# A change to a kernel

A Trainium2 kernel in raw Bass. Each change is traced through the code before it is run; then its result is given, and at the end why.

## The inputs

From the reference program:

~~~python
kernel_name = 'mk_seq_preln_d2_jaxref_r4_7ef2dd'
~~~

The reference program's inputs, by name, type and shape:

~~~text
L0_attn_x: float32 [16, 512, 256]
L0_attn_w_lhs: float32 [1, 1, 256]
L0_attn_w_rhs: float32 [1, 1, 256]
L0_ffn_kernel: bfloat16 [256, 256]
L0_ffn_input_scale: float32 [1]
L0_ffn_kernel_scale: float32 [1]
L0_ffn_bias: bfloat16 [256]
L1_attn_norm_w: float32 [256]
L1_attn_norm_b: float32 [256]
L1_attn_in_proj_w: float32 [1024, 256]
L1_attn_in_proj_b: float32 [1024]
L1_attn_conv_w: float32 [512, 1, 4]
L1_attn_conv_b: float32 [512]
L1_attn_x_proj_w: float32 [32, 512]
L1_attn_x_proj_b: float32 [32]
L1_attn_dt_proj_w: float32 [512, 512]
L1_attn_dt_proj_b: float32 [512]
L1_attn_A_log: float32 [512, 16]
L1_attn_D_param: float32 [512]
L1_attn_out_proj_w: float32 [256, 512]
L1_attn_out_proj_b: float32 [256]
L1_ffn_gate_w: float32 [8, 256]
L1_ffn_experts_gate_up: float32 [8, 704, 256]
L1_ffn_experts_down: float32 [8, 256, 352]
L1_ffn_shared_gate_w: float32 [704, 256]
L1_ffn_shared_up_w: float32 [704, 256]
L1_ffn_shared_down_w: float32 [256, 704]
L1_ffn_shared_expert_gate_w: float32 [1, 256]
~~~

## The kernel

This version passes the check below. Parts that the changes do not touch are left out, as marked.

~~~python
import concourse.bass as bass
from concourse import mybir
from contextlib import ExitStack
NB, T, D = 16, 512, 256
P = 128
TT = T // P
DC = D // P
DI = 512
MC = DI // P
NS = 16
TAPS = 4
E, I, SI = 8, 352, 704
NT = NB * TT
SLOTS_T = NT * 2 + E
# ... lines 15 to 20 stand in the diff
u32 = mybir.dt.uint32
ALU = mybir.AluOpType
ACT = mybir.ActivationFunctionType
AX = mybir.AxisListType
class Banks:
    def __init__(self, tensors, full):
        self.tensors, self.full = tensors, full
        self.fills, self.last = [0] * len(full), [None] * len(full)
# ... lines 29 to 32 left out
        self.last[bank] = name
    def may_fill(self, eng, name, b, done, before):
        bank, _, last, _ = self.uses[name]
        if last:
            for sem, i in self.uses[last][3]:
                done(eng, sem, b, i)
        else:
            for sem, _ in self.uses[self.last[bank]][3]:
                before(eng, sem, b)
    def filled(self, eng, name, b):
        bank, fills = self.uses[name][:2]
        eng.wait_ge(self.full[bank], b * self.fills[bank] + 2 + fills)
    def fill_sem(self, name):
        return self.full[self.uses[name][0]]
    def __getitem__(self, name):
        return self.tensors[self.uses[name][0]]
def build(nc, a, out):
# ... lines 50 to 52 left out
    bd = nc.dram_tensor("b_scratch", (NB * NS, T), fp32, kind="Internal").ap()
# ... lines 54 to 56 left out
    with top:
# ... lines 58 to 60 left out
        def sem(name):
            taken.append(nc.alloc_semaphore(name=name))
            return taken[-1]
        ident = psb("ident", [P, P])
        identb = psb("identb", [P, P], bf16)
        oh = psb("oh", [P, 2, NT, E])
        topw = psb("topw", [P, NT, 2])
        sharew = psb("sharew", [P, NT])
        place = psb("weights", [P, DC * 2 * SI + len(SC) * D])
        w_su = place[:, 0:DC * 2 * SI].rearrange("p (c n) -> p c n", c=DC)
        w_sd = place[:, DC * 2 * SI:].rearrange("p (c n) -> p c n", c=len(SC))
        banks = [top.enter_context(nc.psum_tensor(f"bank{k}", [P, 512], fp32)) for k in range(8)]
        layers(nc, sem, a, ident, identb, oh, topw, sharew, place, w_su, w_sd, banks, x3_d, x4_d, bd, xs_d)
        nc.clear_and_free_semaphores(taken)
        nc.all_engine_barrier()
        experts(nc, sem, a, out, ident, oh, topw, sharew, w_su, w_sd, banks, x3_d, x4_d, base_d, xs_d, ys_d)
def layers(nc, sem, a, ident, identb, oh, topw, sharew, place, w_su, w_sd, banks, x3_d, x4_d, bd, xs_d):
    ctx = ExitStack()
    with ctx:
        def sb(name, shape, dt=fp32):
            return ctx.enter_context(nc.sbuf_tensor(name, shape, dt))
        w_in = place[:, 0:DC * 2 * DI].rearrange("p (c n) -> p c n", c=DC)
        w_dt = place[:, DC * 2 * DI:DC * 2 * DI + MC * DI].rearrange("p (c n) -> p c n", c=MC)
        w_x = sb("w_x", [P, MC, 2 * NS])
# ... lines 85 to 91 left out
        fbias = sb("fbias", [P, D], bf16)
        nw, nb_ = sb("nw", [P, DC]), sb("nb_", [P, DC])
        in_b, in_bh = sb("in_b", [P, 2 * MC]), sb("in_bh", [P, 2 * MC])
        cw, cb = sb("cw", [P, MC, TAPS]), sb("cb", [P, MC])
# ... lines 96 to 103 stand in the diff
        iota8 = sb("iota8", [P, E])
        nought = sb("nought", [P, TT])
        x = sb("x", [P, TT, D])
        xn = sb("xn", [P, TT, D])
# ... lines 108 to 112 left out
        xl, xr = sb("xl", [P, DC, T]), sb("xr", [P, DC, T])
        nmax, rsum, rinv = sb("nmax", [P, TT]), sb("rsum", [P, TT]), sb("rinv", [P, TT])
        prob = sb("prob", [P, TT, T])
        probT = sb("probT", [P, MC, T])
        x1 = sb("x1", [P, TT, D])
        r4T = sb("r4T", [P, DC, T])
        xb, yb = (r4T[:, k, :].bitcast(bf16).rearrange("p (t d) -> p t d", t=TT) for k in range(2))
# ... lines 120 to 122 left out
        qT = sb("qT", [P, DC, T], bf16)
        x2 = sb("x2", [P, TT, D])
        res = sb("res", [P, TT, D])
        base3 = sb("base3", [P, 2, TT, D])
        r4 = xn
# ... lines 128 to 141 stand in the diff
        lg = sb("lg", [P, TT, E + 1])
        lmax, lsum, lrec = sb("lmax", [P, TT]), sb("lsum", [P, TT]), sb("lrec", [P, TT])
# ... lines 144 to 150 stand in the diff
                  "norm_ve": ["ve1", "ve2", "ve3"], "norm_rstd": ["rstd1", "mean_rstd1", "shift1", "rstd2", "mean_rstd2", "shift2", "rstd3", "mean_rstd3", "shift3"],
                  "norm5_step": ["ve5", "rstd5", "mean_rstd5", "shift5"],
# ... lines 153 to 159 stand in the diff
            if name not in sems:
                sems[name] = sem(name)
            return sems[name]
        PER = dict(x_loaded=1, stats5=1, mv5=1, xn_ready=1, xl_ready=DC, xr_ready=DC, neg_max=TT, prob_ready=TT,
                   inv_ready=1, probT_ready=TT, x1_ready=2, xb_ready=1, q_ready=1, qT_ready=1, yb_ready=2, yb2_ready=1,
                   x2_ready=1, res_ready=1, base_a=1, base_ready=1, r4_ready=1, r4T_ready=DC, zh_ready=MC,
# ... lines 166 to 172 stand in the diff
                "x3_stored": 16, "x4_stored": 16}
        def done(eng, name, b, i=None):
            name, i = PLACE.get(name, (name, i))
            n, k = PER[name], UNIT.get(name, 1)
            i = n - 1 if i is None else i
            eng.wait_ge(S(name), b * (n * k) + k * (2 + i))
        def before(eng, name, b, i=0):
            name = PLACE.get(name, (name,))[0]
            n, k = PER[name], UNIT.get(name, 1)
            if isinstance(b, int) and b == 0:
                i = max(i, 0)
            eng.wait_ge(S(name), b * (n * k) + k * (1 + i))
        attn = Banks(banks[2:3], [sem("attn_full")])
        proj = Banks(banks[0:2], [sem(f"proj_full{k}") for k in range(2)])
        late = Banks(banks[3:4], [sem("late_full")])
        scan = Banks(banks[4:6], [sem(f"scan_full{k}") for k in range(2)])
        order = [(f"xT{c}", ("xr_ready", c)) for c in range(DC)]
        order += [(f"score{i}", ("neg_max", i), ("prob_ready", i)) for i in range(TT)]
        order += [(f"probT{t}", ("probT_ready", t)) for t in range(TT)] + [(f"av{k}", ("x1_ready", k)) for k in range(2)]
        order += [("qT", ("qT_ready", 0))] + [(f"ffn{k}", ("yb_ready", k)) for k in range(2)]
# ... lines 193 to 205 stand in the diff
        for name, reader in [(f"out{k}", ("x3_ready", k)) for k in range(2)] + \
# ... lines 207 to 220 stand in the diff
        def spread(*steps):
            return [[g, next(g, END)] for g in steps]
        def issue(streams, n):
            for stream in streams:
                while stream[1] <= n:
                    stream[1] = next(stream[0], END)
        def turns(eng, scans, attention_of, projections_of, late_of, weights_here=lambda: None):
            issue(spread(attention_of(0, 0)), END - 1)
            weights_here()
            streams = spread(projections_of(0, 0), attention_of(1, 1))
# ... lines 231 to 240 left out
            turn(NB - 3, 1)
            turn(NB - 2, 0, attention=False)
            turn(NB - 1, 1, projections=False, attention=False)
            issue(spread(late_of(NB - 1, 1)), END - 1)
# ... lines 245 to 258 stand in the diff
                 (w_x, a["w_x"].rearrange("(c p) n -> p c n", p=P)), (w_out, a["w_out"].rearrange("(c p) n -> p c n", p=P)),
                 (w_gate, a["w_gate"].rearrange("(c p) n -> p c n", p=P))]
        def ap(t):
            return t if isinstance(t, bass.AP) else t[tuple(slice(None) for _ in t.shape)]
        def start_at_one(eng, names, bank_sems=()):
            for name in names:
                eng.sem_inc(S(name), UNIT.get(name, 1))
            for s in bank_sems:
                eng.sem_inc(s, 1)
        block = ctx.enter_context(nc.Block())
        @block.sync
        def _(sp_):
# ... lines 271 to 273 left out
            def load(b):
                before(sp_, "x1_ready", b)
                sp_.dma_start(x[:, :, :], x_v[:, bass.ds(b * TT, TT), :]).then_inc(S("x_loaded"), 16)
# ... lines 277 to 290 left out
            def store(b, par):
                done(sp_, "x3_ready", b)
                sp_.dma_start(x3_v[:, bass.ds(b * TT, TT), :], base3[:, par, :, :]).then_inc(S("x3_stored"), 16)
                done(sp_, "x4_ready", b)
                sp_.dma_start(x4_v[:, bass.ds(b * TT, TT), :], x4[:, :, :]).then_inc(S("x4_stored"), 16)
            def turn(b, par, with_late=True, with_load=True):
# ... lines 297 to 302 left out
                rows(b, range(8, NS))
            load(1)
            turn(0, 0, with_late=False)
            with sp_.Fori(0, NB // 2 - 2) as i:
                turn(i * 2 + 1, 1)
                turn(i * 2 + 2, 0)
            turn(NB - 3, 1)
            turn(NB - 2, 0, with_load=False)
            done(sp_, "dt_raw", NB - 1)
            for half, name in enumerate(("s_g", "s_u")):
                sp_.dma_start(w_su[:, :, half * SI:(half + 1) * SI], a[name].rearrange("(c p) n -> p c n", p=P)).then_inc(w_sloaded, 16)
            for k, (at, size) in enumerate(SC):
                sp_.dma_start(w_sd[0:size, k, :], a["s_dn"][at:at + size, :]).then_inc(w_sloaded, 16)
            turn(NB - 1, 1, with_load=False)
            store(NB - 1, 1)
            sp_.wait_ge(w_sloaded, 16 * (2 + len(SC)))
            sp_.wait_ge(S("x3_stored"), 16 * (NB + 1))
            sp_.wait_ge(S("x4_stored"), 16 * (NB + 1))
            sp_.wait_ge(xs_zeroed, 16 * (SLOTS_T // 2))
        @block.gpsimd
        def _(pool):
# ... lines 324 to 328 left out
            g.memset(ident[:, :], 0.0).then_inc(id_zero, 1)
            g.memset(identb[:, :], 0.0).then_inc(id_zero, 1)
            pool.wait_ge(id_zero, 2)
            for m in (ident, identb):
                g.affine_select(out=m[:, :], in_=m[:, :], compare_op=ALU.not_equal, fill=1.0, base=0,
                                pattern=[[-1, P]], channel_multiplier=1).then_inc(id_ready, 1)
            g.iota(iota8[:, :], pattern=[[1, E]], base=0, channel_multiplier=0,
                   allow_small_or_imprecise_dtypes=True).then_inc(iota_ready, 1)
            def rstd_of(b, n, mvn):
# ... lines 338 to 342 left out
                g.tensor_tensor(shift[:, mvn, :], mv[:, mvn, :, 0], rstd[:, mvn, :], ALU.mult).then_inc(S(f"mean_rstd{n}"), 1)
# ... lines 344 to 353 left out
            def projections_of(b, par):
# ... lines 355 to 357 left out
                g.tensor_tensor(r34[:, :], rstd[:, 2, :], rstd[:, 2, :], ALU.mult).then_inc(S("sq4"), 1)
                done(pool, "sq4", b)
                g.tensor_tensor(r34[:, :], r34[:, :], mv[:, 2, :, 1], ALU.mult).then_inc(S("mul4"), 1)
# ... lines 361 to 374 left out
                g.tensor_tensor(base3[:, par, :, :], base3[:, par, :, :], res[:, :, :], ALU.add).then_inc(S("base_ready"), 1)
                yield AT["delta"]
                for m in range(MC):
                    done(pool, "dt_ln", b, m)
                    g.tensor_tensor(delta[:, par, m, :], delta[:, par, m, :], sp[:, m, :], ALU.add).then_inc(S("delta_ready"), 1)
            def late_of(b, par):
# ... lines 381 to 398 stand in the diff
        @block.scalar
        def _(act):
            f = nc.scalar.activation
            act.wait_ge(a_loaded, 16 * len(small))
            f(amat[:, :, :], alog[:, :, :], ACT.Exp).then_inc(consts, 1)
# ... lines 404 to 408 left out
            def attention_of(b, par):
                yield AT["xn"]
                normed(b, 1, 0, x, xn, "xn_ready")
                for c in range(DC):
                    yield AT["xl"][c]
                    attn.filled(act, f"xT{c}", b)
                    f(xl[:, c, :], attn[f"xT{c}"][:, :], ACT.Copy, scale=wl[:, c:c + 1]).then_inc(S("xl_ready"), 1)
                    f(xr[:, c, :], attn[f"xT{c}"][:, :], ACT.Copy, scale=wr[:, c:c + 1]).then_inc(S("xr_ready"), 1)
# ... lines 417 to 421 left out
                for t in range(TT):
                    yield AT["probT"][t]
                    attn.filled(act, f"probT{t}", b)
                    f(probT[:, t, :], attn[f"probT{t}"][:, :], ACT.Copy).then_inc(S("probT_ready"), 1)
# ... lines 426 to 429 left out
                f(qs[:, :, :], xb[:, :, :], ACT.Copy, scale=rs_in[:, 0:1]).then_inc(S("q_scaled"), 1)
# ... lines 431 to 433 left out
                f(qT[:, :, :], qp.rearrange("p (c t) -> p c t", c=DC), ACT.Copy).then_inc(S("qT_ready"), 1)
                for k in range(2):
                    yield AT["ffn"][k]
                    attn.filled(act, f"ffn{k}", b)
                    f(yb[:, 2 * k:2 * k + 2, :], attn[f"ffn{k}"][:, :].rearrange("p (j d) -> p j d", j=2), ACT.Copy,
                      scale=s_both[:, 0:1]).then_inc(S("yb_ready"), 1)
            def projections_of(b, par):
# ... lines 441 to 449 left out
                for c in range(DC):
                    proj.filled(act, f"r4T{c}", b)
                    f(r4T[:, c, :], proj[f"r4T{c}"][:, :], ACT.Identity, bias=nb_[:, c:c + 1],
                      scale=nw[:, c:c + 1]).then_inc(S("r4T_ready"), 1)
# ... lines 454 to 461 left out
                def tanh_of(m):
                    done(act, "conv_ready", b, m)
                    f(proj[f"in{m}"][:, :], ch[:, m % 2, :], ACT.Tanh).then_inc(S("conv_tanh"), 1)
                steps = [(AT["tap"][m], 1, tap_of, m) for m in range(MC)] + [(AT["tanh"][m], 0, tanh_of, m) for m in range(MC)]
                for at, _, step, m in sorted(steps, key=lambda x: x[:2]):
# ... lines 467 to 477 stand in the diff
                        .then_inc(S("zh_ready"), 1)
                    f(proj[f"in{MC + m}"][:, :], proj[f"in{MC + m}"][:, :], ACT.Tanh, bias=in_bh[:, MC + m:MC + m + 1], scale=0.5)\
                        .then_inc(S("zt_ready"), 1)
                def raw_of(m):
                    proj.filled(act, f"dt{m}", b)
                    f(delta[:, par, m, :], proj[f"dt{m}"][:, :], ACT.Relu, bias=dt_b[:, m:m + 1])
                    f(sp[:, m, :], proj[f"dt{m}"][:, :], ACT.Abs, bias=dt_b[:, m:m + 1]).then_inc(S("dt_raw"), 1)
                def exp_of(m):
                    done(act, "dt_raw", b, m)
                    f(sp[:, m, :], sp[:, m, :], ACT.Exp, scale=-1.0).then_inc(S("dt_exp"), 1)
                steps = [(AT["raw"][m], 1, raw_of, m) for m in range(MC)] + [(AT["sp_exp"][m], 0, exp_of, m) for m in range(MC)]
# ... lines 489 to 494 left out
                for m in range(MC):
                    f(sp[:, m, :], sp[:, m, :], ACT.Ln, bias=1.0).then_inc(S("dt_ln"), 1)
            def late_of(b, par):
# ... lines 498 to 500 left out
                for c in range(DC):
                    yield AT["x4T"][c]
                    late.filled(act, f"x4T{c}", b)
                    f(x4T[:, c, :], late[f"x4T{c}"][:, :], ACT.Copy).then_inc(S("x4T_ready"), 1)
                yield AT["lexp"]
                done(act, "lsub_ready", b)
# ... lines 507 to 518 stand in the diff
        @block.vector
        def _(dve):
            v = nc.vector
            dve.wait_ge(a_loaded, 16 * len(small))
            dve.wait_ge(consts, 1)
            v.tensor_scalar(amat[:, :, :], amat[:, :, :], -1.0, None, ALU.mult).then_inc(amat_ready, 1)
            v.tensor_scalar(in_bh[:, :], in_b[:, :], 0.5, None, ALU.mult).then_inc(amat_ready, 1)
            v.tensor_scalar(cwh[:, :, :], cw[:, :, :], 0.5, None, ALU.mult).then_inc(conv_consts, 1)
            v.tensor_scalar(cbh[:, :], cb[:, :], 0.5, None, ALU.mult).then_inc(conv_consts, 1)
# ... lines 528 to 533 stand in the diff
            for k in range(1, TAPS):
                dve.wait_ge(conv_consts, k + 2)
                v.tensor_tensor(cwsum[:, :, k:k + 1], cwsum[:, :, k - 1:k], cwh[:, :, k:k + 1], ALU.add).then_inc(conv_consts, 1)
            dve.wait_ge(conv_consts, 2 + TAPS)
            v.tensor_tensor(cbias[:, :], in_b[:, 0:MC], cwsum[:, :, TAPS - 1:TAPS].rearrange("p m a -> p (m a)"), ALU.mult).then_inc(conv_consts, 1)
# ... lines 539 to 543 left out
            def to_e4m3(q, m, wait, e_sem):
                v.tensor_scalar(m.bitcast(i32), q.bitcast(i32), 0x7F800000, None, ALU.bitwise_and).then_inc(e_sem[0], 1)
                wait(0)
                v.tensor_scalar(m, m, 2.0 ** -6, 1.5 * 2.0 ** 20, ALU.max, ALU.mult).then_inc(e_sem[1], 1)
# ... lines 548 to 552 left out
                v.tensor_scalar(q, m, 3.4e38 / 460.0, 0.0, ALU.mult, ALU.mult).then_inc(e_sem[4], 1)
            kq_q, kq_m = qs[:, 0:DC, :], qm[:, 0:DC, :]
            v.tensor_scalar(kq_q, kern[:, :, :], rs_k[:, 0:1], None, ALU.mult).then_inc(kq_chain, 1)
            dve.wait_ge(kq_chain, 1)
            to_e4m3(kq_q, kq_m, lambda n: dve.wait_ge(kq_chain, n + 2), [kq_chain] * 5)
            dve.wait_ge(kq_chain, 6)
            v.tensor_tensor(kq[:, :, :], kq_m, kq_q, ALU.add).then_inc(kq_chain, 1)
            dve.wait_ge(kq_chain, 7)
            dve.wait_ge(zero_ready, 4)
            dve.wait_ge(iota_ready, 1)
            def stats(b, n, mvn, src):
# ... lines 564 to 572 left out
                dve.sem_inc(waited, 1)
# ... lines 574 to 576 left out
            def attention_of(b, par):
# ... lines 578 to 580 left out
                for i in range(TT):
                    yield AT["maxs"][i]
                    attn.filled(dve, f"score{i}", b)
                    v.tensor_reduce(nmax[:, i:i + 1], attn[f"score{i}"][:, :], AX.X, ALU.max, negate=True).then_inc(S("neg_max"), 1)
# ... lines 585 to 597 left out
                stats(b, 2, 1, x1)
                yield AT["q_dve"]
                done(dve, "q_scaled", b)
                names = SHARED["q_step"][1:]
# ... lines 602 to 610 stand in the diff
                yield AT["stats3"]
                done(dve, "x2_ready", b)
                stats(b, 3, 2, x2)
                def conv(m):
# ... lines 615 to 617 left out
                    for k in range(1, TAPS):
                        done(dve, "conv_tap", b, (TAPS - 1) * m + k - 1)
                        v.scalar_tensor_tensor(lead[:, k:T], xz[:, 0:T - k], cwh[:, m, TAPS - 1 - k:TAPS - k], lead[:, k:T],
# ... lines 621 to 648 stand in the diff
                    late.filled(dve, f"out{k}", b)
                    if k == 0:
                        done(dve, "base_ready", b)
                    x3 = base3[:, par, 2 * k:2 * k + 2, :]
                    v.tensor_tensor(x3, late[f"out{k}"][:, :].rearrange("p (j d) -> p j d", j=2), x3, ALU.add).then_inc(S("x3_ready"), 1)
# ... lines 654 to 658 left out
                v.tensor_copy(lg[:, :, :], late["logit"][:, 0:TT * (E + 1)].rearrange("p (t e) -> p t e", e=E + 1)).then_inc(S("lg_ready"), 1)
                done(dve, "lg_ready", b)
                v.tensor_reduce(lmax[:, :], lg[:, :, 0:E], AX.X, ALU.max).then_inc(S("lmax_ready"), 1)
# ... lines 662 to 666 left out
                v.tensor_reduce(lsum[:, :], lexp[:, :, :], AX.X, ALU.add).then_inc(S("lsum_ready"), 1)
# ... lines 668 to 674 left out
                dve.sem_inc(waited, 1)
# ... lines 676 to 679 left out
                dve.sem_inc(waited, 1)
                for j in range(TT):
                    last = v.max_index(i8[:, j, :], m8[:, j, :], score[:, j, :])
                last.then_inc(S("idx_ready"), 1)
                done(dve, "idx_ready", b)
# ... lines 685 to 696 stand in the diff
                done(dve, "sg1_ready", b)
                v.reciprocal(sg2[:, :], sg1[:, :]).then_inc(S("sg2_ready"), 1)
                done(dve, "sg2_ready", b)
# ... lines 700 to 712 stand in the diff
                    issue(streams, n)
                    done(dve, "da_ready", b, n)
# ... lines 715 to 717 left out
                    v.tensor_tensor_scan(h[:, s % 2, m, :], db(n)[:, :], dbu[:, n % 4, :], 0.0, ALU.mult, ALU.add)\
                        .then_inc(S("scan_done"), 1)
# ... lines 720 to 726 left out
        def _(pe):
            mm, tr = nc.tensor.matmul, nc.tensor.transpose
            pe.wait_ge(id_ready, 2)
            def attention_of(b, par):
                for c in range(DC):
# ... lines 732 to 736 left out
                    last.then_inc(attn.fill_sem(f"xT{c}"), 1)
                for i in range(TT):
                    yield AT["scores"][i]
                    if i == 0:
                        done(pe, "xl_ready", b)
# ... lines 742 to 747 stand in the diff
                    yield AT["probT_pe"][t]
                    if t == 0:
                        done(pe, "prob_ready", b)
                    attn.may_fill(pe, f"probT{t}", b, done, before)
                    for i in range(TT):
                        last = tr(attn[f"probT{t}"][:, i * P:(i + 1) * P], prob[:, i, t * P:(t + 1) * P], ident[:, :])
                    last.then_inc(attn.fill_sem(f"probT{t}"), 1)
                for k in range(2):
                    yield AT["av"][k]
                    if k == 0:
# ... lines 758 to 766 stand in the diff
                yield AT["qT_pe"]
                done(pe, "q_ready", b)
                attn.may_fill(pe, "qT", b, done, before)
# ... lines 770 to 773 left out
                last.then_inc(attn.fill_sem("qT"), 1)
                if isinstance(b, int) and b == 0:
                    pe.wait_ge(kq_chain, 7)
                for k in range(2):
# ... lines 778 to 784 left out
                    last.then_inc(attn.fill_sem(f"ffn{k}"), 1)
            def projections_of(b, par):
                yield AT["r4T_pe"]
                done(pe, "r4_ready", b)
                for c in range(DC):
# ... lines 790 to 792 left out
                    last.then_inc(proj.fill_sem(f"r4T{c}"), 1)
                def in_proj(m):
                    proj.may_fill(pe, f"in{m}", b, done, before)
                    for c in range(DC):
                        if c:
# ... lines 798 to 833 stand in the diff
                    if m == 0:
                        done(pe, "acc_ready", b)
                    scan.may_fill(pe, f"yT{m}", b, done, before)
                    for t in range(TT):
                        last = tr(scan[f"yT{m}"][:, t * P:(t + 1) * P], acc[:, t, m * P:(m + 1) * P], ident[:, :])
                    last.then_inc(scan.fill_sem(f"yT{m}"), 1)
                for k in range(2):
# ... lines 841 to 850 left out
                    last.then_inc(late.fill_sem(f"out{k}"), 1)
                for c in range(DC):
# ... lines 853 to 858 left out
                    last.then_inc(late.fill_sem(f"x4T{c}"), 1)
                yield AT["logit"]
                done(pe, "x4T_ready", b)
                late.may_fill(pe, "logit", b, done, before)
                for j in range(TT):
                    for c in range(DC):
                        last = mm(late["logit"][:, j * (E + 1):(j + 1) * (E + 1)], x4T[:, c, j * P:(j + 1) * P], w_gate[:, c, :],
# ... lines 866 to 871 stand in the diff
                    scan.may_fill(pe, f"hT{s}.{t}", b, done, before)
                    for m in range(MC):
                        last = tr(scan[f"hT{s}.{t}"][:, m * P:(m + 1) * P], h[:, s % 2, m, t * P:(t + 1) * P], ident[:, :])
                    last.then_inc(scan.fill_sem(f"hT{s}.{t}"), 1)
# ... lines 876 to 885 left out
def experts(nc, sem, a, out, ident, oh, topw, sharew, w_su, w_sd, banks, x3_d, x4_d, base_d, xs_d, ys_d):
    ctx = ExitStack()
    with ctx:
        def sb(name, shape, dt=fp32):
            return ctx.enter_context(nc.sbuf_tensor(name, shape, dt))
        def sems(name):
            return [sem(f"{name}{k}") for k in range(2)]
        IC = [(0, 128), (128, 128), (256, 96)]
# ... lines 894 to 913 left out
        w_loaded = sem("ew_loaded")
        waited = sem("waited_")
        tri_made, ones_made, tst_made, both_made = sem("tri_made"), sem("ones_made"), sem("tst_made"), sem("both_made")
        counted, chain, pos_ready = sem("counted"), sem("pos_chain"), sem("pos_ready")
        row_in = [sem(f"row_in{k}") for k in range(ND)]
        idx_copied = [sem(f"idx_copied{k}") for k in range(ND)]
        row_free = [sem(f"row_free{k}") for k in range(ND)]
        dispatched = [sem(f"dispatched{k}") for k in range(ND)]
        xe, xeT = sb("xe", [P, 2, D]), sb("xeT", [P, 2, DC, P])
        gt, gg, hh = sb("gt", [P, 2, I]), sb("gg", [P, 2, I]), sb("hh", [P, 2, I])
        hT = sb("hT", [P, 2, len(IC), P])
# ... lines 925 to 952 left out
        with nc.Block() as block:
# ... lines 954 to 999 left out
            def _(pe):
# ... lines 1001 to 1005 left out
                mm, tr = nc.tensor.matmul, nc.tensor.transpose
# ... lines 1007 to 1083 left out
            def _(dve):
# ... lines 1085 to 1128 left out
                def base(p, par, i):
# ... lines 1130 to 1147 left out
        with nc.Block() as block:
# ... lines 1149 to 1175 left out
            def _(pe):
                mm, tr = nc.tensor.matmul, nc.tensor.transpose
# ... lines 1178 to 1245 left out
        with nc.Block() as block:
# ... lines 1247 to 1257 left out
            def _(pool):
                g = nc.gpsimd
                with pool.Fori(0, NT // ND) as t:
                    for k in range(ND):
# ... lines 1262 to 1266 left out
                        pool.sem_inc(waited, 1)
# ... lines 1268 to 1285 left out
            def _(act):
                with act.Fori(0, NT // ND) as t:
                    for k in range(ND):
                        act.wait_ge(fin_ready[k], t + 2)
                        act.dma_start(flat[bass.ds((t * ND + k) * P, P), :], fin[:, k, :]).then_inc(stored[k], 16)
# ... lines 1291 to 1294 left out
def kernel(L0_attn_x, L0_attn_w_lhs, L0_attn_w_rhs, L0_ffn_kernel, L0_ffn_input_scale, L0_ffn_kernel_scale, L0_ffn_bias,
# ... lines 1296 to 1302 left out
    def t(w):
        return np.swapaxes(np.asarray(w), -1, -2)
    def column(vec):
        return np.asarray(vec).reshape(-1, P).T
    given = dict(
# ... lines 1308 to 1314 stand in the diff
        e_gu=t(L1_ffn_experts_gate_up), e_dn=t(L1_ffn_experts_down),
        s_g=t(L1_ffn_shared_gate_w), s_u=t(L1_ffn_shared_up_w), s_dn=t(L1_ffn_shared_down_w))
    nc = bacc.Bacc("TRN2", target_bir_lowering=False, num_devices=1)
# ... lines 1318 to 1326 left out
~~~

## The check

Each version is built for the chip and then run in the instruction-level simulator with its race detector on. The run must end, and the outputs must be finite and agree with the reference within bounds. A version can fail by a data race, a semaphore race, a deadlock, NaN or inf, wrong values, a read of memory that it has not written, or a refusal by the build. The simulator fills memory that was never written with NaN and refuses most reads of bytes that still belong to an earlier tile.

## Change 1, to the kernel above

~~~diff
--- before.py
+++ after.py
@@ -15,6 +15,8 @@
 EPS = 1e-5
 SC = [(c * P, min(P, SI - c * P)) for c in range((SI + P - 1) // P)]
 UNITS = NS * MC
+ON_POOL = list(range(1, NS - 2, 2))
+ON_DVE = [s for s in range(NS) if s not in ON_POOL]
 fp32 = mybir.dt.float32
 bf16 = mybir.dt.bfloat16
 i32 = mybir.dt.int32
@@ -96,8 +98,9 @@
         cwh, cbh = sb("cwh", [P, MC, TAPS]), sb("cbh", [P, MC])
         cwsum, cbias = sb("cwsum", [P, MC, TAPS]), sb("cbias", [P, MC])
         edge = sb("edge", [P, MC, TAPS - 1])
-        xb_b, xb_c = sb("xb_b", [NS, 1]), sb("xb_c", [P, NS])
+        xb_all = sb("xb_all", [2 * NS, 1])
         dt_b, dpar = sb("dt_b", [P, MC]), sb("dpar", [P, MC])
+        ddiag = sb("ddiag", [P, MC, P])
         alog, amat = sb("alog", [P, MC, NS]), sb("amat", [P, MC, NS])
         out_b = sb("out_b", [P, D])
         half, eps = sb("half", [P, TT]), sb("eps", [P, TT])
@@ -128,14 +131,15 @@
         zs = sb("zs", [P, 2, MC, T])
         cs = sb("cs", [P, MC, T])
         ch, sp = cs[:, 0:2, :], cs
-        u = sb("u", [P, 2, MC, T])
+        u = sb("u", [P, MC, T])
         delta, du = sb("delta", [P, 2, MC, T]), sb("du", [P, MC, T])
-        bs = sb("bs", [NS, T])
+        bs = sb("bs", [2 * NS, T])
         cT = sb("cT", [P, 2, TT, NS])
         bbc = sb("bbc", [P, 4, T])
         dbu = sb("dbu", [P, 4, T])
         h = sb("h", [P, 2, MC, T])
         acc = sb("acc", [P, TT, DI])
+        hTc = sb("hTc", [P, 2, DI])
         zero = acc[:, 0, :]
         x4 = sb("x4", [P, TT, D])
         x4T = sb("x4T", [P, DC, T])
@@ -144,7 +148,6 @@
         lsub, lexp, score = sb("lsub", [P, TT, E]), sb("lexp", [P, TT, E]), sb("score", [P, TT, E])
         m8 = sb("m8", [P, TT, E])
         i8, f8 = sb("i8", [P, TT, E], u32), sb("f8", [P, TT, E])
-        ohb = sb("ohb", [P, 2, TT, E])
         sg, sg1, sg2 = sb("sg", [P, TT]), sb("sg1", [P, TT]), sb("sg2", [P, TT])
         sems = {}
         SHARED = {"norm_stats": ["stats1", "stats2", "stats3"], "norm_mv": ["mv1", "mv2", "mv3"],
@@ -153,7 +156,7 @@
                   "inner_step": ["sq4", "mul4", "ve4", "rstd4"],
                   "q_step": ["q_scaled", "q_expo", "q_magic", "q_added", "q_rounded", "q_nan"],
                   "router_step": ["lg_ready", "lmax_ready", "lsub_ready", "lsum_ready", "lrec_ready", "score_ready", "max_ready",
-                                  "idx_ready", "idxf_ready", "oh_ready", "sg1_ready", "sg2_ready"]}
+                                  "idx_ready", "idxf_ready", "sg1_ready", "sg2_ready"]}
         PLACE = {step: (group, i) for group, steps in SHARED.items() for i, step in enumerate(steps)}
         def S(name):
             name = PLACE.get(name, (name,))[0]
@@ -166,7 +169,7 @@
                    zt_ready=MC, zs_ready=MC, conv_first=MC, conv_tap=MC * (TAPS - 1), conv_ready=MC, conv_tanh=MC,
                    u_ready=MC, dt_raw=MC, dt_exp=MC, dt_ln=MC, delta_ready=MC, du_ready=MC, bs_ready=1,
                    b_stored=1, cT_ready=1, b_row0=4, b_row1=4, b_row2=4, b_row3=4, da_ready=UNITS, dbu_ready=UNITS,
-                   scan_done=UNITS, acc_ready=NS * TT, y2_ready=MC, y3_ready=MC, x3_ready=2, x3_stored=1, x4_ready=1,
+                   scan_done=UNITS, acc_init=TT, acc_ready=len(ON_DVE) * TT, scaled=len(ON_POOL) * TT, acc_added=len(ON_POOL) * TT, y3_ready=MC, x3_ready=2, x3_stored=1, x4_ready=1,
                    x4_stored=1, x4T_ready=DC, lexp_ready=1, sg_ready=1, routed=1,
                    **{group: len(steps) for group, steps in SHARED.items()})
         UNIT = {"x_loaded": 16, "b_stored": 16, "b_row0": 16, "b_row1": 16, "b_row2": 16, "b_row3": 16,
@@ -193,13 +196,14 @@
         for name, *readers in order:
             attn.add(name, 0, *readers)
         order = [(f"r4T{c}", ("r4T_ready", c)) for c in range(DC)] + [(f"in{m}", ("u_ready", m)) for m in range(MC)]
-        order += [("xB", ("bs_ready", 0))]
-        for m in range(MC):
-            order += [(f"in{MC + m}", ("zs_ready", m)), (f"dt{m}", ("dt_raw", m))]
-        order += [("xC", ("cT_ready", 0))]
+        order += [("xBC", ("bs_ready", 0)), ("dt0", ("dt_raw", 0)), ("cT", ("cT_ready", 0)), (f"in{MC}", ("zs_ready", 0))]
+        for m in range(1, MC):
+            order += [(f"dt{m}", ("dt_raw", m)), (f"in{MC + m}", ("zs_ready", m))]
         for n, (name, *readers) in enumerate(order):
             proj.add(name, n % 2, *readers)
-        order = [(f"hT{s}.{t}", ("acc_ready", s * TT + t)) for s in range(NS) for t in range(TT)]
+        order = [(f"uD{t}", ("acc_init", t)) for t in range(TT)]
+        order += [(f"hT{s}.{t}", ("acc_ready", ON_DVE.index(s) * TT + t) if s in ON_DVE else ("scaled", ON_POOL.index(s) * TT + t))
+                  for s in range(NS) for t in range(TT)]
         order += [(f"yT{m}", ("y3_ready", m)) for m in range(MC)]
         for n, (name, *readers) in enumerate(order):
             scan.add(name, n % 2, *readers)
@@ -207,14 +211,14 @@
                             [(f"x4T{c}", ("x4T_ready", c)) for c in range(DC)] + [("logit", ("lg_ready", 0))]:
             late.add(name, 0, reader)
         AT = dict(
-            yT=(0, 0, 2, 2), y=(1, 2, 3, 3), out=(3, 6), x3=(7, 11), stats5=12, rstd5=12, x4=13, x4T_pe=(15, 18),
-            x4T=(17, 19), logit=23, lg=26, lexp=27, score=29, route=32,
-            stats3=0, rstd3=0, res=1, r4=2, r4T_pe=5, r4T=6, in_x=(8, 10, 15, 17), tap=(10, 12, 17, 19), conv=(11, 13, 18, 20),
-            tanh=(12, 14, 19, 21), u=(14, 16, 21, 23), base=14, xB_pe=24, bs=28,
-            in_z=(26, 31, 36, 41), z=(28, 33, 38, 43), zs=(30, 35, 40, 45),
-            dt_pe=(27, 32, 37, 42), raw=(32, 37, 42, 47), sp_exp=(33, 38, 43, 48), xC_pe=47, cT=50, sp_ln=52, delta=55,
-            stats1=5, rstd1=5, xn=7, xT=(10, 13), xl=(12, 15), scores=(16, 22, 26, 30), maxs=(19, 25, 29, 32),
-            probs=(20, 26, 30, 33), probT_pe=(33, 35, 37, 39), probT=(35, 37, 39, 41), av=(42, 47), x1=(45, 51),
+            yT=(0, 0, 1, 1), y=(1, 1, 2, 2), uD=(2, 2, 3, 3), acc0=(2, 2, 3, 3), out=(4, 8), x3=(6, 10), stats5=12, rstd5=12, x4=13,
+            x4T_pe=(15, 18), x4T=(17, 19), logit=23, lg=26, lexp=27, score=29, route=32,
+            stats3=0, rstd3=0, res=1, r4=2, r4T_pe=5, r4T=6, in_x=(9, 11, 16, 18), tap=(11, 13, 18, 20), conv=(12, 14, 19, 21),
+            tanh=(13, 15, 20, 22), u=(15, 17, 22, 24), base=14, xBC_pe=24, bs=26, cT_pe=30, cT=32,
+            in_z=(32, 38, 44, 50), z=(34, 40, 46, 52), zs=(36, 42, 48, 54),
+            dt_pe=(26, 34, 40, 46), raw=(30, 38, 44, 50), sp_exp=(31, 40, 45, 51), sp_ln=52, delta=54,
+            stats1=5, rstd1=5, xn=7, xT=(9, 12), xl=(11, 14), scores=(15, 18, 22, 26), maxs=(18, 21, 25, 29),
+            probs=(18, 21, 25, 29), probT_pe=(30, 33, 35, 37), probT=(32, 34, 36, 38), av=(40, 46), x1=(45, 51),
             stats2=52, rstd2=52, xb=53, q=54, q_dve=56, q_add=57, qT_pe=60, qT=61, ffn_pe=(62, 63), ffn=(63, 64), x2=64)
         END = 1000
         LAG = MC + 1
@@ -245,14 +249,14 @@
         def db(n):
             return banks[6 + n % 2]
         w_loaded, w_sloaded, a_loaded, zero_ready, xs_zeroed = sem("w_loaded"), sem("w_sloaded"), sem("a_loaded"), sem("zero_ready"), sem("xs_zeroed")
-        waited = sem("waited")
+        waited, waited_pe = sem("waited"), sem("waited_pe")
         id_zero, id_ready, iota_ready = sem("id_zero"), sem("id_ready"), sem("iota_ready")
-        consts, kq_chain, amat_ready = sem("consts"), sem("kq_chain"), sem("amat_ready")
+        consts, kq_chain, amat_ready, diag_ready = sem("consts"), sem("kq_chain"), sem("amat_ready"), sem("diag_ready")
         conv_consts = sem("conv_consts")
         small = [(wl, a["w_lhs"]), (wr, a["w_rhs"]), (s_in, a["s_in"].partition_broadcast(P)),
                  (s_k, a["s_k"].partition_broadcast(P)), (fbias, a["fbias"].partition_broadcast(P)), (nw, a["norm_w"]),
                  (nb_, a["norm_b"]), (in_b, a["in_b"]), (cw, a["conv_w"].rearrange("(m p) a k -> p m (a k)", p=P)),
-                 (cb, a["conv_b"]), (xb_b, a["x_bb"]), (xb_c, a["x_bc"].partition_broadcast(P)),
+                 (cb, a["conv_b"]), (xb_all, a["x_b"]),
                  (dt_b, a["dt_b"]), (dpar, a["d_param"]), (alog, a["a_log"].rearrange("(m p) s -> p m s", p=P)),
                  (out_b, a["out_b"].partition_broadcast(P)), (kern, a["kernel"].rearrange("(c p) n -> p c n", p=P))]
         large = [(w_in, a["w_in"].rearrange("(c p) n -> p c n", p=P)), (w_dt, a["w_dt"].rearrange("(c p) n -> p c n", p=P)),
@@ -381,18 +385,27 @@
                 yield AT["rstd5"]
                 rstd_of(b, 5, 3)
             def scans(b, par, streams):
+                def add_scaled(s, t):
+                    if s not in ON_POOL:
+                        return
+                    k = ON_POOL.index(s) * TT + t
+                    done(pool, "scaled", b, k)
+                    done(pool, "acc_ready", b, ON_DVE.index(s - 1) * TT + t)
+                    g.tensor_tensor(acc[:, t, :], acc[:, t, :], hTc[:, k % 2, :], ALU.add).then_inc(S("acc_added"), 1)
                 for n in range(UNITS):
                     s, m = divmod(n, MC)
                     if n < MC:
                         if n == 0:
                             before(pool, "dbu_ready", b)
                         done(pool, "delta_ready", b, m)
-                        g.tensor_tensor(du[:, m, :], delta[:, par, m, :], u[:, par, m, :], ALU.mult).then_inc(S("du_ready"), 1)
+                        g.tensor_tensor(du[:, m, :], delta[:, par, m, :], u[:, m, :], ALU.mult).then_inc(S("du_ready"), 1)
                         done(pool, "du_ready", b, m)
                     if m == 0:
                         done(pool, f"b_row{s % 4}", b, s // 4)
                     before(pool, "scan_done", b, n - 3)
                     g.tensor_tensor(dbu[:, n % 4, :], du[:, m, :], bbc[:, s % 4, :], ALU.mult).then_inc(S("dbu_ready"), 1)
+                    if n >= LAG + 2:
+                        add_scaled(*divmod(n - LAG - 2, TT))
                     issue(streams, n - 3)
                 issue(streams, END - 1)
             turns(pool, scans, attention_of, projections_of, late_of)
@@ -467,11 +480,12 @@
                     yield at
                     step(m)
                 yield AT["bs"]
-                proj.filled(act, "xB", b)
+                proj.filled(act, "xBC", b)
                 before(act, "b_stored", b)
-                f(bs[:, :], proj["xB"][0:NS, :], ACT.Identity, bias=xb_b[:, 0:1]).then_inc(S("bs_ready"), 1)
+                before(act, "cT_ready", b)
+                f(bs[:, :], proj["xBC"][0:2 * NS, :], ACT.Identity, bias=xb_all[:, 0:1]).then_inc(S("bs_ready"), 1)
                 done(act, "bs_ready", b)
-                act.dma_start(bd[bass.ds(b * NS, NS), :], bs[:, :]).then_inc(S("b_stored"), 16)
+                act.dma_start(bd[bass.ds(b * NS, NS), :], bs[0:NS, :]).then_inc(S("b_stored"), 16)
                 def z_of(m):
                     proj.filled(act, f"in{MC + m}", b)
                     f(zs[:, par, m, :], proj[f"in{MC + m}"][:, :], ACT.Identity, bias=in_bh[:, MC + m:MC + m + 1], scale=0.5)\
@@ -507,12 +521,28 @@
                 f(lexp[:, :, :], lsub[:, :, :], ACT.Exp).then_inc(S("lexp_ready"), 1)
                 f(sg[:, :], lg[:, :, E], ACT.Exp, scale=-1.0).then_inc(S("sg_ready"), 1)
             def scans(b, par, streams):
+                def scale_state(s, t):
+                    if s not in ON_POOL:
+                        return
+                    k = ON_POOL.index(s) * TT + t
+                    scan.filled(act, f"hT{s}.{t}", b)
+                    before(act, "acc_added", b, k - 1)
+                    f(hTc[:, k % 2, :], scan[f"hT{s}.{t}"][:, :], ACT.Copy, scale=cT[:, par, t, s:s + 1]).then_inc(S("scaled"), 1)
+                def start_acc():
+                    for t in range(TT):
+                        yield AT["acc0"][t]
+                        scan.filled(act, f"uD{t}", b)
+                        f(acc[:, t, :], scan[f"uD{t}"][:, :], ACT.Copy).then_inc(S("acc_init"), 1)
+                done(act, "cT_ready", b)
+                streams = spread(start_acc()) + streams
                 for n in range(UNITS):
                     s, m = divmod(n, MC)
                     if n < MC:
                         done(act, "delta_ready", b, m)
                     before(act, "scan_done", b, n - 1)
                     f(db(n)[:, :], delta[:, par, m, :], ACT.Exp, scale=amat[:, m, s:s + 1]).then_inc(S("da_ready"), 1)
+                    if n >= LAG:
+                        scale_state(*divmod(n - LAG, TT))
                     issue(streams, n - 1)
                 issue(streams, END - 1)
             turns(act, scans, attention_of, projections_of, late_of)
@@ -528,6 +558,10 @@
             v.tensor_tensor(s_both[:, :], s_in[:, :], s_k[:, :], ALU.mult)
             v.reciprocal(rs_in[:, :], s_in[:, :])
             v.reciprocal(rs_k[:, :], s_k[:, :]).then_inc(amat_ready, 1)
+            dve.wait_ge(id_ready, 2)
+            for m in range(MC):
+                last = v.tensor_scalar(ddiag[:, m, :], ident[:, :], dpar[:, m:m + 1], None, ALU.mult)
+            last.then_inc(diag_ready, 1)
             dve.wait_ge(amat_ready, 3)
             dve.wait_ge(conv_consts, 2)
             v.tensor_copy(cwsum[:, :, 0:1], cwh[:, :, 0:1]).then_inc(conv_consts, 1)
@@ -602,9 +636,7 @@
                 to_e4m3(qs[:, :, :], qm[:, :, :], lambda n: done(dve, names[n], b), [S(n) for n in names])
                 yield AT["x2"]
                 done(dve, "yb_ready", b)
-                for j in range(TT):
-                    last = v.tensor_tensor(yb[:, j, :], yb[:, j, :], fbias[:, :], ALU.add)
-                last.then_inc(S("yb2_ready"), 1)
+                v.tensor_tensor(yb[:, :, :], yb[:, :, :], fbias[:, :].unsqueeze(1).broadcast_to([P, TT, D]), ALU.add).then_inc(S("yb2_ready"), 1)
                 done(dve, "yb2_ready", b)
                 v.tensor_tensor(x2[:, :, :], x1[:, :, :], yb[:, :, :], ALU.add).then_inc(S("x2_ready"), 1)
             def projections_of(b, par):
@@ -621,28 +653,29 @@
                                                ALU.mult, ALU.add).then_inc(S("conv_tap" if k < TAPS - 1 else "conv_ready"), 1)
                 def u_of(m):
                     done(dve, "conv_tanh", b, m)
-                    v.scalar_tensor_tensor(u[:, par, m, :], proj[f"in{m}"][:, :], 1.0, ch[:, m % 2, :], ALU.add, ALU.mult)\
+                    if m == 0:
+                        before(dve, "du_ready", b)
+                        before(dve, "acc_init", b)
+                    v.scalar_tensor_tensor(u[:, m, :], proj[f"in{m}"][:, :], 1.0, ch[:, m % 2, :], ALU.add, ALU.mult)\
                         .then_inc(S("u_ready"), 1)
                 def zs_of(m):
                     done(dve, "zt_ready", b, m)
                     v.scalar_tensor_tensor(zs[:, par, m, :], proj[f"in{MC + m}"][:, :], 1.0, zs[:, par, m, :], ALU.add, ALU.mult)\
                         .then_inc(S("zs_ready"), 1)
+                def cT_of(m):
+                    proj.filled(dve, "cT", b)
+                    v.tensor_copy(cT[:, par, :, :], proj["cT"][:, 0:TT * 2 * NS].rearrange("p (t s) -> p t s", s=2 * NS)[:, :, NS:2 * NS])\
+                        .then_inc(S("cT_ready"), 1)
                 steps = [(AT["conv"][m], 1, conv, m) for m in range(MC)] + [(AT["u"][m], 0, u_of, m) for m in range(MC)] + \
-                        [(AT["zs"][m], 2, zs_of, m) for m in range(MC)]
+                        [(AT["zs"][m], 2, zs_of, m) for m in range(MC)] + [(AT["cT"], 3, cT_of, 0)]
                 for at, _, step, m in sorted(steps, key=lambda x: x[:2]):
                     yield at
                     step(m)
-                yield AT["cT"]
-                proj.filled(dve, "xC", b)
-                v.tensor_tensor(cT[:, par, :, :], proj["xC"][:, 0:TT * NS].rearrange("p (t s) -> p t s", s=NS),
-                                xb_c[:, :].unsqueeze(1).broadcast_to([P, TT, NS]), ALU.add).then_inc(S("cT_ready"), 1)
             def late_of(b, par):
                 for m in range(MC):
                     yield AT["y"][m]
                     yT = scan[f"yT{m}"][:, :]
                     scan.filled(dve, f"yT{m}", b)
-                    v.scalar_tensor_tensor(yT, u[:, par, m, :], dpar[:, m:m + 1], yT, ALU.mult, ALU.add).then_inc(S("y2_ready"), 1)
-                    done(dve, "y2_ready", b, m)
                     v.tensor_tensor(zs[:, par, m, :], yT, zs[:, par, m, :], ALU.mult).then_inc(S("y3_ready"), 1)
                 for k in range(2):
                     yield AT["x3"][k]
@@ -685,12 +718,8 @@
                 v.tensor_copy(f8[:, :, :], i8[:, :, :]).then_inc(S("idxf_ready"), 1)
                 done(dve, "idxf_ready", b)
                 for k in range(2):
-                    for j in range(TT):
-                        last = v.tensor_scalar(ohb[:, k, j, :], iota8[:, :], f8[:, j, k:k + 1], None, ALU.is_equal)
-                last.then_inc(S("oh_ready"), 1)
-                done(dve, "oh_ready", b)
-                for k in range(2):
-                    v.tensor_copy(oh[:, k, bass.ds(b * TT, TT), :], ohb[:, k, :, :])
+                    v.tensor_tensor(oh[:, k, bass.ds(b * TT, TT), :], iota8[:, :].unsqueeze(1).broadcast_to([P, TT, E]),
+                                    f8[:, :, k:k + 1].broadcast_to([P, TT, E]), ALU.is_equal)
                 v.tensor_copy(topw[:, bass.ds(b * TT, TT), :], m8[:, :, 0:2])
                 done(dve, "sg_ready", b)
                 v.tensor_scalar(sg1[:, :], sg[:, :], 1.0, None, ALU.add).then_inc(S("sg1_ready"), 1)
@@ -700,13 +729,17 @@
                 v.tensor_copy(sharew[:, bass.ds(b * TT, TT)], sg2[:, :]).then_inc(S("routed"), 1)
             def scans(b, par, streams):
                 def add_state(s, t):
+                    if s in ON_POOL:
+                        return
                     scan.filled(dve, f"hT{s}.{t}", b)
                     hT, c = scan[f"hT{s}.{t}"], cT[:, par, t, s:s + 1]
                     if s == 0:
-                        v.tensor_scalar(acc[:, t, :], hT[:, :], c, None, ALU.mult).then_inc(S("acc_ready"), 1)
+                        done(dve, "acc_init", b, t)
+                    elif s - 1 in ON_POOL:
+                        done(dve, "acc_added", b, ON_POOL.index(s - 1) * TT + t)
                     else:
-                        done(dve, "acc_ready", b, (s - 1) * TT + t)
-                        v.scalar_tensor_tensor(acc[:, t, :], hT[:, :], c, acc[:, t, :], ALU.mult, ALU.add).then_inc(S("acc_ready"), 1)
+                        done(dve, "acc_ready", b, ON_DVE.index(s - 1) * TT + t)
+                    v.scalar_tensor_tensor(acc[:, t, :], hT[:, :], c, acc[:, t, :], ALU.mult, ALU.add).then_inc(S("acc_ready"), 1)
                 done(dve, "cT_ready", b)
                 for n in range(UNITS):
                     s, m = divmod(n, MC)
@@ -742,6 +775,8 @@
                         done(pe, "xr_ready", b)
                     attn.may_fill(pe, f"score{i}", b, done, before)
                     for c in range(DC):
+                        if c:
+                            yield AT["scores"][i] + 1
                         last = mm(attn[f"score{i}"][:, :], xl[:, c, i * P:(i + 1) * P], xr[:, c, :], start=c == 0, stop=c == DC - 1)
                     last.then_inc(attn.fill_sem(f"score{i}"), 1)
                 for t in range(TT):
@@ -758,9 +793,9 @@
                         done(pe, "probT_ready", b)
                     attn.may_fill(pe, f"av{k}", b, done, before)
                     for i in (2 * k, 2 * k + 1):
-                        if i % 2:
-                            yield AT["av"][k] + 1
                         for t in range(TT):
+                            if t % 2 == 0 and (t or i % 2):
+                                yield AT["av"][k] + i % 2 * 2 + t // 2
                             last = mm(attn[f"av{k}"][:, (i % 2) * D:(i % 2 + 1) * D], probT[:, t, i * P:(i + 1) * P], xn[:, t, :],
                                       start=t == 0, stop=t == TT - 1)
                     last.then_inc(attn.fill_sem(f"av{k}"), 1)
@@ -798,36 +833,38 @@
                             yield 0.5
                         last = mm(proj[f"in{m}"][:, :], w_in[:, c, m * P:(m + 1) * P], r4T[:, c, :], start=c == 0, stop=c == DC - 1)
                     last.then_inc(proj.fill_sem(f"in{m}"), 1)
-                def xB_of():
+                def xBC_of():
                     done(pe, "u_ready", b)
-                    proj.may_fill(pe, "xB", b, done, before)
+                    proj.may_fill(pe, "xBC", b, done, before)
                     for k in range(MC):
                         if k == 2:
                             yield 1
-                        last = mm(proj["xB"][0:NS, :], w_x[:, k, 0:NS], u[:, par, k, :], start=k == 0, stop=k == MC - 1)
-                    last.then_inc(proj.fill_sem("xB"), 1)
+                        last = mm(proj["xBC"][0:2 * NS, :], w_x[:, k, :], u[:, k, :], start=k == 0, stop=k == MC - 1)
+                    last.then_inc(proj.fill_sem("xBC"), 1)
+                def cT_of():
+                    done(pe, "bs_ready", b)
+                    proj.may_fill(pe, "cT", b, done, before)
+                    pe.sem_inc(waited_pe, 1)
+                    for t in range(TT):
+                        last = tr(proj["cT"][:, t * 2 * NS:(t + 1) * 2 * NS], bs[:, t * P:(t + 1) * P], ident[0:2 * NS, 0:2 * NS])
+                    last.then_inc(proj.fill_sem("cT"), 1)
+                    yield 0
                 def dt_proj(m):
                     proj.may_fill(pe, f"dt{m}", b, done, before)
                     for k in range(MC):
                         if k:
                             yield k
-                        last = mm(proj[f"dt{m}"][:, :], w_dt[:, k, m * P:(m + 1) * P], u[:, par, k, :], start=k == 0, stop=k == MC - 1)
+                        last = mm(proj[f"dt{m}"][:, :], w_dt[:, k, m * P:(m + 1) * P], u[:, k, :], start=k == 0, stop=k == MC - 1)
                     last.then_inc(proj.fill_sem(f"dt{m}"), 1)
                 done(pe, "r4T_ready", b)
-                steps = [(AT["in_x"][m], in_proj(m)) for m in range(MC)] + [(AT["xB_pe"], xB_of())]
-                for m in range(MC):
-                    steps += [(AT["in_z"][m], in_proj(MC + m)), (AT["dt_pe"][m], dt_proj(m))]
+                steps = [(AT["in_x"][m], in_proj(m)) for m in range(MC)] + [(AT["xBC_pe"], xBC_of()), (AT["dt_pe"][0], dt_proj(0))]
+                steps += [(AT["cT_pe"], cT_of()), (AT["in_z"][0], in_proj(MC))]
+                for m in range(1, MC):
+                    steps += [(AT["dt_pe"][m], dt_proj(m)), (AT["in_z"][m], in_proj(MC + m))]
                 for at, step in steps:
                     yield at
                     for later in step:
                         yield at + later
-                yield AT["xC_pe"]
-                proj.may_fill(pe, "xC", b, done, before)
-                for t in range(TT):
-                    for k in range(MC):
-                        last = mm(proj["xC"][:, t * NS:(t + 1) * NS], u[:, par, k, t * P:(t + 1) * P], w_x[:, k, NS:2 * NS],
-                                  start=k == 0, stop=k == MC - 1)
-                last.then_inc(proj.fill_sem("xC"), 1)
             def late_of(b, par):
                 for m in range(MC):
                     yield AT["yT"][m]
@@ -866,6 +903,17 @@
                                   start=c == 0, stop=c == DC - 1)
                 last.then_inc(late.fill_sem("logit"), 1)
             def scans(b, par, streams):
+                def u_times_d():
+                    for t in range(TT):
+                        yield AT["uD"][t]
+                        if isinstance(b, int) and b == 0 and t == 0:
+                            pe.wait_ge(diag_ready, 1)
+                        done(pe, "u_ready", b)
+                        scan.may_fill(pe, f"uD{t}", b, done, before)
+                        for m in range(MC):
+                            last = mm(scan[f"uD{t}"][:, m * P:(m + 1) * P], u[:, m, t * P:(t + 1) * P], ddiag[:, m, :], start=True, stop=True)
+                        last.then_inc(scan.fill_sem(f"uD{t}"), 1)
+                streams = streams[:1] + spread(u_times_d()) + streams[1:]
                 def transpose_state(s, t):
                     if t == 0:
                         done(pe, "scan_done", b, s * MC + MC - 1)
@@ -1308,7 +1356,7 @@
         x=L0_attn_x, w_lhs=column(L0_attn_w_lhs), w_rhs=column(L0_attn_w_rhs), kernel=L0_ffn_kernel, s_in=L0_ffn_input_scale,
         s_k=L0_ffn_kernel_scale, fbias=L0_ffn_bias, norm_w=column(L1_attn_norm_w), norm_b=column(L1_attn_norm_b),
         w_in=t(L1_attn_in_proj_w), in_b=column(L1_attn_in_proj_b), conv_w=L1_attn_conv_w, conv_b=column(L1_attn_conv_b),
-        w_x=t(L1_attn_x_proj_w), x_bb=np.asarray(L1_attn_x_proj_b)[:NS].reshape(NS, 1), x_bc=np.asarray(L1_attn_x_proj_b)[NS:],
+        w_x=t(L1_attn_x_proj_w), x_b=np.asarray(L1_attn_x_proj_b).reshape(2 * NS, 1),
         w_dt=t(L1_attn_dt_proj_w), dt_b=column(L1_attn_dt_proj_b), a_log=L1_attn_A_log, d_param=column(L1_attn_D_param),
         w_out=t(L1_attn_out_proj_w), out_b=L1_attn_out_proj_b,
         w_gate=np.concatenate([t(L1_ffn_gate_w), t(L1_ffn_shared_expert_gate_w)], 1),
~~~

### Trace

**1. The diff in order.**
- `ON_POOL` = 1,3,…,13 and `ON_DVE` = the even states plus 15.
- SBUF: `xb_all`, `ddiag`, `hTc` and 32-row `bs` are added; `u` loses its parity; `ohb` goes.
- Semaphores: `acc_init`=4, `acc_ready`=36, `scaled`=28, `acc_added`=28; `y2_ready` and `oh_ready` go.
- Projection banks: `xBC`, `dt0`, `cT`, then alternating `in`/`dt`. Scan banks gain `uD0..3` ahead of `hT`.
- `AT` is rescheduled.
- Pool adds `hTc` to `acc`. Activation starts `acc` and scales odd states. Vector builds `ddiag`, copies `cT` and merges the broadcasts. TensorE splits its work, transposes `bs` and forms u·D.
- Host: one `x_b` input.

**2. Space and shapes.** `u` gives back 8 KiB per partition; `ddiag` takes 2 KiB and `hTc` 4 KiB, so the total shrinks. `cT` in PSUM is 4·32 = 128 fp32 columns, within a bank. The transpose of `bs[0:32, 128]` uses a 32×32 identity and gives `[128, 32]`; columns 16..31 are C, with the bias already added by `xb_all`. Legal and equal to the old result.

**3. u·D.** `lhsT = u[:, m, t*P:(t+1)*P]` with `ddiag[:, m, :]` gives row t, column d·D[d]. Four `start=True` matmuls share a bank in disjoint columns. The Trainium skill's PSUM page says such a start clears written bits over the bank, not data. Nothing accumulates afterwards, so the values stay. `ddiag` reads `ident` after `id_ready` 2 and `dpar` after `a_loaded`; TensorE waits for `diag_ready`.

**4. Is single-buffered `u` overwritten early?** Batch b+1's `u_of(0)` runs at slot 15 of batch b's scan. It waits for `du_ready` ≥ (b+1)·4+1, all four products of b, and for `acc_init` likewise, so all `uD` matmuls were read out. `du` follows `delta`, which follows `dt_raw` and hence `dt_proj`; `xBC` precedes those on TensorE, whose matmuls complete in order. Both waits are met by slots 0..4. Covered.

**5. `acc` order.** Activation writes `acc[:, t]` after `uD{t}` is filled. TensorE issues it at slots 2,3, after the previous batch's `yT` at 0,1, which reads `acc`. State 0 waits `acc_init` t. State 1 on Pool waits `scaled` and `acc_ready` of state 0. State 2 waits `acc_added` of state 1. State 15 waits `acc_ready` of 14. Every pair of writers has a wait between them.

**6. `hTc`, two slots.** For k=5, `before(acc_added, k-1)` needs 28b+1+4, so adds 0..3 are done, and slot 1 was last used by k=3. For k=0 at symbolic b the value 28b means the previous batch's adds through k=26 are done, which frees slot 0. For the integer b=0 the index is clamped to 0. The last is 27, state 13 t=3; Activation reaches it at n=60 and Pool at n=62, both below 64, so no tail is needed.

**7. `cT` and `bs` reuse.** `cT[:, par]` of b−1 is read by Activation up to state 13. Vector's state 14 waits for all four `acc_added` of 13 before the later rewrite. `bs` is rewritten after `b_stored` and `cT_ready` of the previous batch.

**8. `h` reuse.** Vector no longer waits for odd `hT` inside `add_state`. Scan n=4s+8 rewrites `h[:, s%2, 0]`, which `hT{s}.3` reads. `da_ready` of that n only implies `scaled` (s,2). The lines between the `da_ready` wait and the scan are left out. If `add_state` stands there, a race follows; if a separate wait on the transposes stands there, it is unaffected. The printed lines do not decide it. States 14 and 15 remain on Vector, so the batch boundary is covered.

**9. Scan banks.** `uD0,uD2`, `hT*.0,.2` and `yT0,yT2` alternate in bank 4, the rest in bank 5. `hT0.0` waits `acc_init` 2. `uD0` waits all `y3_ready` of the previous batch; Vector issues those by slot 2, and Activation, which issues slot 2 at n=3, has already issued exponentials 0..3. No cycle.

**10. Projection banks.** `in4` at 32 waits `dt_raw` 0 (slot 30). `dt1` at 34 waits `cT_ready` (32). `in5` at 38 waits `zs` 0 (36). `dt2` at 40 waits raw 1 (38). `in7` at 50 waits `zs` 2 (48). Each reader is scheduled earlier than the refill.

**11. Attention bank against Activation's new wait.** `score1` is filled at TensorE slot 18 and waits `prob_ready` 0, slot 18 on Activation, issued at n=19 after `scale_state` of index 14 (state 3, t=2). That needs TensorE to have issued transpose 14 before its slot-18 stream work. With a transpose at n−4 ahead of `issue`, index 14 is done; with the opposite order only 13 would be, and a deadlock would follow. The TensorE loop is left out. The neighbours are looser: `score2` at 22 needs index 15, `x4T1` at 18 needs index 13, and `probT1` at 33 needs 28.

**12. Pool/Vector/Activation cycle?** Activation at n needs at most Pool's add of index n−7, issued at Pool n. That needs `dbu` n (scans to n−4) and Vector's add of index n−11 (at n−6). All indices go backwards, so these three make progress.

**13. Start values and `zero`.** New names need the start-at-one increment; the list is left out, though all waits assume one convention. `zero = acc[:, 0, :]` feeds the clearing DMAs. Its first rewrite moves from Vector to Activation, but still follows Vector's `u_ready` through `uD0`; the wait on the clearing is left out.

**14. Routing.** `oh` is written directly as `is_equal` of `[P,TT,E]` broadcasts after `idxf_ready`. `yb` plus a broadcast `fbias` computes the same sum. The later steps keep their waits.

**15. Weighing.** No printed line is broken. The riskiest access is the rewrite of `u`, closed by `before(dve, "du_ready", b)` and `before(dve, "acc_init", b)`. The remaining risks are the unseen `h` wait (a race) and the tight slot 18 (a deadlock). A pass is forecast with moderate confidence.

Verdict before the run: it passes the check (chance of passing: 63 in 100).

### Result

The version failed with a data race.

~~~text
RaceCondition: Single-core race (core 0)
WRITE(weights) without proper synchronization with prior op READ(weights) which is PE instruction #6480, but this WRITE is only synchronized with PE instructions through #6474. The current op is SDMA packets on HWDGE queue of SP (qSPDynamicHW) engines 0,1,2,3,4,5,6,7,8,9,10,11,12,13,14,15 (#373 on engine 0).
Prior Instruction I-13213 :  PE Matmult out=[dt.float32@bank1_set:[[512, 128], [1, 512]]] in=[dt.float32@r4T_set+512:[[1024, 128], [1, 512]], dt.float32@weights_set+1920:[[4352, 128], [1, 128]]] start_tensor_calc=False stop_tensor_calc=True tile_size=(128, 128) tile_position=(0, 0)  update:S[proj_full1]++1
Current Instruction I-729 :  SP DMACopy wait:S[dt_raw]>=65 out=[dt.float32@weights_set:[[4352, 128], [1408, 2], [1, 704]]] in=[dt.float32@in_s_g_set:[[704, 128], [90112, 2], [1, 704]]] queue=qSPDynamicHW mode=Copy oob_is_err=True cce_op=AluOpType.bypass single_packet=False ant_dge_precooked=True  update:S[w_sloaded]+=16
~~~

## Trying a fix

The write is the sync queue's DMA of `s_g` into `w_su`, which waits for `dt_raw` >= 65, that is 15*4 + 5. The read is TensorE #6480 on `weights` at offset 1920 = 1024 + 7*128: the c=1 matmul of `in7` through `w_in`. Both views lie in `place`. Formerly each `in{MC + m}` preceded `dt{m}`, so the reader of `dt3` proved every projection matmul finished. The change's new `steps` on TensorE put `in7` after `dt3`, and the same order stands in the `proj` list; the wait in the sync block was not moved along. A repair can make the load wait for a reader of `in7`. `zs_ready` comes after `proj.filled` for `in7`, and TensorE completes the `w_dt` matmuls earlier. Changing this wait keeps the new schedule. The `w_sd` loads follow it too.

~~~diff
--- before.py
+++ after.py
@@ -313,5 +313,5 @@
             turn(NB - 3, 1)
             turn(NB - 2, 0, with_load=False)
-            done(sp_, "dt_raw", NB - 1)
+            done(sp_, "zs_ready", NB - 1)
             for half, name in enumerate(("s_g", "s_u")):
                 sp_.dma_start(w_su[:, :, half * SI:(half + 1) * SI], a[name].rearrange("(c p) n -> p c n", p=P)).then_inc(w_sloaded, 16)
~~~

`zs_ready` also counts MC per batch, so the wait is again for 65, its final value, and it covers `in7` and every matmul before it. The sync queue is held from slot 50 to slot 54 of the scan of NB-2; likely its rows for that scan are already issued, and the next batch's scan starts only after slot 54, so no cycle is expected. No space or count changes. A fault in the last batch could still be hidden. Chance of passing: 86 in 100.

The patched version passed the check.

The run confirms that waiting for `zs_ready` orders the loads after `in7`; the patched version was not run on a chip. It cures the fault; the loads now wait for the last `zs_ready`. The try's "every projection matmul" is too wide: the old `xC` followed `dt3`, though it read `w_x`, outside `place`. That the rows were already issued was a guess at left-out lines.

## Why change 1 failed

The deciding rule is that a write after another engine's read needs a wait that proves the last reader complete. TensorE completes its matmuls in order, as the Trainium skill's tensor engine page says, so a wait on one matmul's reader covers the matmuls before it, and that order alone covers none after it. Before the change `dt3` stood behind the last `w_in` read, and that protected the loads. A chip is exposed too: the semaphore is the only ordering between that DMA and TensorE, so `in7` could multiply by shared-expert weights (not run).

The trace in hindsight. No step visited the printed sync block. Step 10 listed the new projection order, but checked only bank refills. It never asked which waits elsewhere used the last `dt_raw` to mean that the weights in `place` were finished with. The printed `done(sp_, "dt_raw", NB - 1)`, the loads into `w_su` and `w_sd`, and the definitions of `w_in` and `w_dt` over `place` showed it, with the old and new orders side by side in the diff.

Step 15's "No printed line is broken" was therefore false, and its list of the remaining risks left this race out. Step 2's space check was sound but said nothing of the shared tensor's lifetime.

The suspicions of steps 8 and 11, a race on `h` and a tight slot 18, concern lines that the patched version keeps unchanged. Neither failed under the check.

To carry over. When a change reorders matmuls on one engine, look in every engine's code for waits that use one matmul's reader as proof that its neighbours are finished, above all before a DMA that overwrites shared weight space. Check that the awaited event still follows the last reader.
